# A change to a kernel

A Trainium2 kernel in Tile for eight cores. Each change is traced through the code before it is run; then its result is given, and at the end why.

## The inputs

From the reference program:

~~~python
kernel_name = 'mk_decoder_postln_d1_seqx_r4_1c490b'
~~~

The reference program's inputs, by name, type and shape, before any split over the cores:

~~~text
x: bfloat16 [16, 256, 512]
fside_S2_0: bfloat16 [256]
ctx_2048: bfloat16 [16, 256, 512]
L0_attn_w_norm: bfloat16 [512]
L0_attn_W_in: bfloat16 [2576, 512]
L0_attn_w_conv: bfloat16 [1024, 1, 4]
L0_attn_dt_bias: bfloat16 [16]
L0_attn_A_log: bfloat16 [16]
L0_attn_W_h2i: bfloat16 [1024, 16]
L0_attn_W_out: bfloat16 [512, 1024]
L0_xattn_k: bfloat16 [32, 512]
L0_ffn_W: bfloat16 [512, 512]
L0_ffn_b: bfloat16 [512]
L0_ffn_lora_A: bfloat16 [8, 16, 512]
L0_ffn_lora_B: bfloat16 [8, 512, 16]
L0_ffn_gate_w: bfloat16 [8, 512]
L0_ffn_gate_b: bfloat16 [8]
~~~

## The kernel

This version passes the check below.

~~~python
import numpy as np
import ml_dtypes
import concourse.tile as tile
import concourse.bass as bass
from concourse import mybir
BF = mybir.dt.bfloat16
F32 = mybir.dt.float32
U16 = mybir.dt.uint16
ALU = mybir.AluOpType
ACT = mybir.ActivationFunctionType
N_CORES = 8
def input_shard_spec():
    ax = ("core_a", "core_b", "hbm")
    return {"x": (ax, None, None), "ctx_2048": (ax, None, None)}
def _const_table():
    I = np.eye(128)
    J = I[::-1]
    bo = np.kron(np.eye(16), np.ones((8, 8)))
    sel16 = np.zeros((128, 256))
    for h in range(16):
        sel16[h, h * 16:(h + 1) * 16] = 1.0
    selx = np.zeros((128, 8, 16))
    for c in range(8):
        selx[:64, c, 2 * c] = 1.0 / 64
        selx[64:, c, 2 * c + 1] = 1.0 / 64
    selT = np.zeros((128, 2, 16))
    for p in range(128):
        for t in range(2):
            selT[p, t, t * 8 + p // 16] = 1.0
    t = np.concatenate([I, J, bo, 2 * I, sel16, selx.reshape(128, -1), selT.reshape(128, -1), np.repeat(I, 2, axis=1)], axis=1)
    return t.astype(ml_dtypes.bfloat16)
def kernel(tc, ins, outs):
    nc = tc.nc
    out = outs[0]
    x_d, ctx_d = ins["x"], ins["ctx_2048"]
    tabn = _const_table()
    ncol = tabn.shape[1]
    tab_d = nc.inline_tensor(tabn, name="ctab")
    iota_d = nc.inline_tensor(np.tile(np.arange(8, dtype=np.float32), (128, 1)), name="iota8")
    kpad_d = nc.dram_tensor("kpad", [32, 640], BF)
    import contextlib
    es = contextlib.ExitStack()
    with es:
        wp = es.enter_context(tc.sbuf_pool(name="w", bufs=1))
        ps = es.enter_context(tc.psum_pool(name="ps", bufs=1))
        BUFS = dict(pj=3, cv=1, mm=1, acc=2, tr=1)
        TAG = dict(pbc="pj", pxi="pj", pz="pj", pdt="pj", pcv="cv", pyi="cv", pxm="mm", pgr="mm", py="mm", pdr="mm", pgk="mm",
                   pY="pj", pr1="acc", po="acc", pf="acc")
        def psum(name, dt=F32, shape=(128, 512)):
            t = TAG.get(name, "tr")
            return ps.tile(list(shape), dt, name=name, tag=t, bufs=BUFS[t])
        krev = wp.tile([32, 640], BF, name="krev")
        nc.gpsimd.memset(krev[:], 0.0)
        grow = wp.tile([1, 136], BF, name="grow")
        nc.gpsimd.memset(grow[:], 0.0)
        warm = wp.tile([128, 512], BF, name="warm")
        nc.vector.memset(warm[:], 0.0)
        nc.scalar.preload_act_table_set("natural_log_exp_and_others")
        x_sb = wp.tile([128, 4, 512], BF, name="x_sb")
        xr = x_d.rearrange("b (s p) d -> s p b d", p=128)
        xv = x_sb[:].rearrange("p (b s) d -> s p b d", s=2)
        tab = wp.tile([128, ncol], BF, name="tab")
        wn = wp.tile([128, 512], BF, name="wn")
        WiT = wp.tile([128, 4, 2576], BF, name="WiT")
        Wi = ins["L0_attn_W_in"]
        def wi(a, n):
            nc.sync.dma_start_transpose(out=WiT[:, :, a:a + n], in_=Wi[a:a + n, :])
        nc.sync.dma_start(out=xv[0], in_=xr[0])
        nc.scalar.dma_start(out=tab[:], in_=tab_d[:, :])
        nc.scalar.dma_start(out=wn[:], in_=bass.AP(tensor=ins["L0_attn_w_norm"], offset=0, ap=[[0, 128], [1, 512]]))
        nc.sync.dma_start(out=xv[1], in_=xr[1])
        wi(2048, 528)
        wcv = wp.tile([128, 8, 4], BF, name="wcv")
        nc.scalar.dma_start(out=wcv[:], in_=ins["L0_attn_w_conv"].rearrange("(c p) o k -> p c (o k)", p=128))
        dtb = wp.tile([16, 1], BF, name="dtb")
        nc.scalar.dma_start(out=dtb[:], in_=ins["L0_attn_dt_bias"][:].unsqueeze(1))
        alog = wp.tile([128, 2], BF, name="alog")
        for t in range(2):
            nc.scalar.dma_start(out=alog[:, t:t + 1], in_=bass.AP(tensor=ins["L0_attn_A_log"], offset=8 * t, ap=[[1, 8], [0, 16], [1, 1]]))
        for q in range(4):
            wi(1024 + 256 * q, 256)
        kraw = wp.tile([32, 512], BF, name="kraw")
        nc.sync.dma_start(out=kraw[:], in_=ins["L0_xattn_k"][:, :])
        wi(0, 512)
        wi(512, 512)
        wh = wp.tile([128, 8, 16], BF, name="wh")
        nc.sync.dma_start(out=wh[:], in_=ins["L0_attn_W_h2i"].rearrange("(c p) h -> p c h", p=128))
        WoT = wp.tile([128, 8, 512], BF, name="WoT")
        nc.sync.dma_start_transpose(out=WoT[:], in_=ins["L0_attn_W_out"][:, :])
        WfT = wp.tile([128, 4, 512], BF, name="WfT")
        nc.sync.dma_start_transpose(out=WfT[:], in_=ins["L0_ffn_W"][:, :])
        GA = wp.tile([128, 4, 144], BF, name="GA")
        nc.sync.dma_start_transpose(out=GA[:, :, 0:128], in_=ins["L0_ffn_lora_A"].rearrange("e r d -> (e r) d"))
        ctx = wp.tile([128, 4, 512], BF, name="ctx")
        nc.sync.dma_start(out=ctx[:], in_=ctx_d.rearrange("b (s p) d -> p (b s) d", p=128))
        I = tab[:, 0:128]
        J = tab[:, 128:256]
        BO = tab[:, 256:384]
        I2 = tab[:, 384:512]
        SEL16 = tab[0:16, 512:768]
        SELX = tab[:, 768:896].rearrange("p (c m) -> p c m", c=8)
        IP = tab[:, 928:1184].rearrange("p (a b) -> p a b", b=2)
        SELT = tab[:, 896:928].rearrange("p (c m) -> p c m", c=2)
        nc.gpsimd.tensor_copy(out=krev[:, 0:512], in_=kraw[:, ::-1])
        nc.sync.dma_start(out=kpad_d[:, :], in_=krev[:])
        tp = es.enter_context(tc.sbuf_pool(name="tp", bufs=3))
        Tg = []
        for g in range(4):
            Tt = tp.tile([128, 8, 512], BF, name="T")
            Tg.append(Tt)
            nc.sync.dma_start(out=Tt[:],
                              in_=bass.AP(tensor=kpad_d, offset=g * 8 * 640, ap=[[1, 128], [640, 8], [1, 512]]))
            if g == 1:
                skip = wp.tile([128, 2], BF, name="skip")
                nc.sync.dma_start(out=skip[:], in_=ins["fside_S2_0"].rearrange("(s p) -> p s", p=128))
                gw = wp.tile([8, 512], BF, name="gw")
                nc.sync.dma_start(out=gw[:], in_=ins["L0_ffn_gate_w"][:, :])
                brow = wp.tile([1, 512], BF, name="brow")
                nc.sync.dma_start(out=brow[:], in_=ins["L0_ffn_b"][:].unsqueeze(0))
                nc.sync.dma_start(out=grow[:, 128:136], in_=ins["L0_ffn_gate_b"][:].unsqueeze(0))
                lBn = wp.tile([128, 4, 8, 16], BF, name="lBn")
                for t in range(4):
                    nc.sync.dma_start(out=lBn[:, t], in_=ins["L0_ffn_lora_B"][:, t * 128:(t + 1) * 128, :].rearrange("e p r -> p e r"))
                iota = wp.tile([128, 8], F32, name="iota")
                nc.sync.dma_start(out=iota[:], in_=iota_d[:, :])
        ones = wp.tile([1, 128], BF, name="ones")
        nc.vector.memset(ones[:], 1.0)
        mhalf = wp.tile([128, 4], F32, name="mhalf")
        nc.gpsimd.memset(mhalf[:], -0.5)
        pwarm = psum("pwarm")
        for i in range(14):
            nc.tensor.matmul(pwarm[:], warm[:, 0:128], warm[:], start=True, stop=True)
        sp = es.enter_context(tc.sbuf_pool(name="s", bufs=2))
        xnT = wp.tile([128, 4, 2, 2, 128], BF, name="xnT")
        epsr = wp.tile([128, 1], F32, name="epsr")
        nc.vector.memset(epsr[:], 1.1920929e-07)
        def rms(p):
            ss = sp.tile([128, 2], F32, name="ss")
            pt = psum("ptx", BF, (128, 4, 2, 128))
            xws = []
            for b in range(2):
                junk = sp.tile([128, 512], BF, name="junk", tag="mine0", bufs=1)
                nc.scalar.activation(out=junk[:], in_=x_sb[:, b * 2 + p], func=ACT.Square, accum_out=ss[:, b:b + 1])
                xw = sp.tile([128, 512], BF, name="xw", tag="xx", bufs=4)
                nc.vector.tensor_tensor(out=xw[:], in0=x_sb[:, b * 2 + p], in1=wn[:], op=ALU.mult)
                xws.append(xw)
            lns = sp.tile([128, 2], F32, name="lns")
            nc.scalar.activation(out=lns[:], in_=ss[:], func=ACT.Ln, scale=1.0 / 512, bias=epsr[:])
            rst = sp.tile([128, 2], F32, name="rst")
            nc.scalar.activation(out=rst[:], in_=lns[:], func=ACT.Exp, scale=-0.5)
            for b in range(2):
                xn = sp.tile([128, 512], BF, name="xn", tag="xx", bufs=4)
                nc.vector.tensor_scalar(out=xn[:], in0=xws[b][:], scalar1=rst[:, b:b + 1], scalar2=None, op0=ALU.mult)
                for kt in range(4):
                    nc.tensor.transpose(pt[:, kt, b], xn[:, kt * 128:(kt + 1) * 128], I)
            nc.vector.tensor_copy(out=xnT[:, :, p], in_=pt[:])
        rms(0)
        rms(1)
        dtb32 = wp.tile([16, 1], F32, name="dtb32")
        nc.vector.tensor_copy(out=dtb32[:], in_=dtb[:])
        nA = wp.tile([128, 2], F32, name="nA")
        nc.scalar.activation(out=nA[:], in_=alog[:], func=ACT.Exp)
        nc.vector.tensor_scalar(out=nA[:], in0=nA[:], scalar1=-1.0, scalar2=None, op0=ALU.mult)
        pdt = psum("pdt", F32, (128, 512))
        for kt in range(4):
            nc.tensor.matmul(pdt[0:16, :], WiT[:, kt, 2048:2064], xnT[:, kt].rearrange("p a b t -> p (a b t)"), start=(kt == 0), stop=(kt == 3))
        dab = wp.tile([16, 512], F32, name="dab")
        nc.scalar.activation(out=dab[:], in_=pdt[0:16, :], func=ACT.Abs, bias=dtb32[:])
        nc.scalar.activation(out=dab[:], in_=dab[:], func=ACT.Exp, scale=-1.0)
        nc.scalar.activation(out=dab[:], in_=dab[:], func=ACT.Ln, bias=1.0)
        drl = wp.tile([16, 512], F32, name="drl")
        nc.vector.tensor_scalar(out=drl[:], in0=pdt[0:16, :], scalar1=dtb32[:], scalar2=0.0, op0=ALU.add, op1=ALU.max)
        dt16 = wp.tile([16, 512], BF, name="dt16")
        nc.vector.tensor_tensor(out=dt16[:], in0=drl[:], in1=dab[:], op=ALU.add)
        dA = wp.tile([128, 2, 2, 2, 128], F32, name="dA")
        for t in range(2):
            pd = psum("pdr")
            nc.tensor.matmul(pd[:], SEL16[:, t * 128:(t + 1) * 128], dt16[:], start=True, stop=True)
            nc.scalar.activation(out=dA[:, t].rearrange("p a b t -> p (a b t)"), in_=pd[:], func=ACT.Exp, scale=nA[:, t:t + 1])
        dg = wp.tile([128, 128, 32], BF, name="dg")
        wcp = wcv[:].rearrange("p c k -> p (c k)").rearrange("p (a b) -> p a b", b=2)
        nc.vector.tensor_tensor(out=dg[:].rearrange("p m (a b) -> p m a b", b=2), in0=IP.unsqueeze(2).broadcast_to([128, 128, 16, 2]),
                                in1=wcp.unsqueeze(1).broadcast_to([128, 128, 16, 2]), op=ALU.mult)
        whT = wp.tile([16, 8, 128], BF, name="whT")
        pw = psum("pw", BF, (128, 8, 128))
        for c in range(8):
            nc.tensor.transpose(pw[0:16, c], wh[:, c], I)
        nc.scalar.copy(out=whT[:], in_=pw[0:16])
        ctxT = wp.tile([128, 2, 4, 128, 2], BF, name="ctxT")
        ctxR = wp.tile([128, 2, 4, 128, 2], BF, name="ctxR")
        skip32 = wp.tile([128, 2], F32, name="skip32")
        nc.vector.tensor_copy(out=skip32[:], in_=skip[:])
        BOs = wp.tile([128, 2, 128], BF, name="BOs")
        for s_ in range(2):
            nc.gpsimd.tensor_scalar(out=BOs[:, s_], in0=BO, scalar1=skip32[:, s_:s_ + 1], scalar2=None, op0=ALU.mult)
        def ctx_setup(s):
            pc = psum("pc", BF, (128, 4, 2, 128))
            for b in range(2):
                for kt in range(4):
                    nc.tensor.transpose(pc[:, kt, b], ctx[:, b * 2 + s, kt * 128:(kt + 1) * 128], I)
            nc.scalar.copy(out=ctxT[:, s].rearrange("p k t b -> p k b t"), in_=pc[:])
            for hf in range(2):
                pr = psum("pr")
                nc.tensor.matmul(pr[:], J, ctxT[:, s, 2 * hf:2 * hf + 2].rearrange("p k t b -> p (k t b)"), start=True, stop=True)
                nc.scalar.copy(out=ctxR[:, s, 2 * hf:2 * hf + 2].rearrange("p k t b -> p (k t b)"), in_=pr[:])
        lB = wp.tile([128, 512], BF, name="lB")
        def ffn_setup():
            pg = psum("pg", BF, (128, 4, 8))
            for kt in range(4):
                nc.tensor.transpose(pg[:, kt], gw[:, kt * 128:(kt + 1) * 128], tab[0:8, 0:8])
            nc.vector.tensor_copy(out=GA[:, :, 128:136], in_=pg[:])
            pl = psum("pl", BF, (128, 4, 128))
            for t in range(4):
                nc.tensor.transpose(pl[:, t], lBn[:, t].rearrange("p e r -> p (e r)"), I)
            nc.vector.tensor_copy(out=lB[:], in_=pl[:].rearrange("p a b -> p (a b)"))
        xiS = wp.tile([128, 8, 2, 259], BF, name="xiS")
        nc.gpsimd.memset(xiS[:, :, :, 0:3], 0.0)
        hst = [wp.tile([128, 2, 2, 128], F32, name=f"hst{p}") for p in range(2)]
        outg = [nc.dram_tensor(f"outg{tt}", [8, 128, 512], BF) for tt in range(4)]
        kvp = es.enter_context(tc.sbuf_pool(name="kvp", bufs=1))
        st = es.enter_context(tc.sbuf_pool(name="st", bufs=4))
        def layernorm(pb, dst):
            s6 = st.tile([128, 6], F32, name="s6")
            nc.vector.bn_stats(out=s6[:], in_=pb[:])
            mv = st.tile([128, 2], F32, name="mv")
            nc.vector.bn_aggr(out=mv[:], in_=s6[:])
            rs = st.tile([128, 1], F32, name="rs")
            nc.vector.tensor_scalar(out=rs[:], in0=mv[:, 1:2], scalar1=1e-5, scalar2=None, op0=ALU.add)
            rs2 = st.tile([128, 1], F32, name="rs2")
            nc.gpsimd.tensor_tensor(out=rs2[:], in0=rs[:], in1=mhalf[:, 0:1], op=ALU.pow)
            nm = st.tile([128, 1], F32, name="nm")
            nc.vector.tensor_scalar(out=nm[:], in0=mv[:, 0:1], scalar1=rs2[:], scalar2=-1.0, op0=ALU.mult, op1=ALU.mult)
            nc.scalar.activation(out=dst, in_=pb[:], func=ACT.Identity, scale=rs2[:], bias=nm[:])
        def mamba(p):
            xn = xnT[:, :, p].rearrange("p k b t -> p k (b t)")
            BC = []
            for which in range(2):
                pb = psum("pbc", F32, (128, 2, 256))
                for t in range(2):
                    c0 = 2064 + which * 256 + t * 128
                    for kt in range(4):
                        nc.tensor.matmul(pb[:, t], WiT[:, kt, c0:c0 + 128], xn[:, kt], start=(kt == 0), stop=(kt == 3))
                sb = sp.tile([128, 2, 256], BF, name=f"bc{which}")
                nc.scalar.copy(out=sb[:], in_=pb[:])
                BC.append(sb)
            pxm = psum("pxm")
            xsl = []
            for c2 in range(4):
                pb = psum("pxi", F32, (128, 2, 2, 128))
                for j in range(2):
                    c0 = 1024 + (c2 * 2 + j) * 128
                    for kt in range(4):
                        nc.tensor.matmul(pb[:, j].rearrange("p b t -> p (b t)"), WiT[:, kt, c0:c0 + 128], xn[:, kt], start=(kt == 0), stop=(kt == 3))
                nc.scalar.copy(out=xiS[:, 2 * c2:2 * c2 + 2, :, 3 + 128 * p:131 + 128 * p], in_=pb[:])
                pv = psum("pcv", F32, (128, 2, 2, 128))
                for j in range(2):
                    c = c2 * 2 + j
                    for k in range(4):
                        nc.tensor.matmul(pv[:, j], dg[:, :, c * 4 + k], xiS[:, c, :, 128 * p + k:128 * p + k + 128], start=(k == 0), stop=(k == 3))
                xs = sp.tile([128, 2, 256], BF, name="xs", bufs=4)
                xsl.append(xs)
                nc.scalar.activation(out=xs[:].rearrange("p c t -> p (c t)"), in_=pv[:].rearrange("p c b t -> p (c b t)"), func=ACT.Silu)
            for c in range(8):
                nc.tensor.matmul(pxm[0:16, 0:256], SELX[:, c], xsl[c // 2][:, c % 2], start=(c == 0), stop=(c == 7))
            g16 = sp.tile([16, 256], BF, name="g16")
            nc.vector.tensor_tensor(out=g16[:], in0=pxm[0:16, 0:256], in1=dt16[:, 256 * p:256 * p + 256], op=ALU.mult)
            pgr = psum("pgr", F32, (128, 2, 256))
            for t in range(2):
                nc.tensor.matmul(pgr[:, t], SEL16[:, t * 128:(t + 1) * 128], g16[:], start=True, stop=True)
            u = sp.tile([128, 2, 256], F32, name="u", bufs=1)
            nc.vector.tensor_tensor(out=u[:], in0=pgr[:], in1=BC[0][:], op=ALU.mult)
            for t in range(2):
                for b in range(2):
                    init = 0.0 if p == 0 else hst[0][:, t, b, 127:128]
                    nc.vector.tensor_tensor_scan(out=hst[p][:, t, b], data0=dA[:, t, p, b], data1=u[:, t, b * 128:(b + 1) * 128],
                                                 initial=init, op0=ALU.mult, op1=ALU.add)
            hc = sp.tile([128, 2, 256], BF, name="hc")
            nc.vector.tensor_tensor(out=hc[:], in0=hst[p][:].rearrange("p a b t -> p a (b t)"), in1=BC[1][:], op=ALU.mult)
            py = psum("py")
            for t in range(2):
                nc.tensor.matmul(py[0:16, 0:256], SELT[:, t], hc[:, t], start=(t == 0), stop=(t == 1))
            y16 = sp.tile([16, 256], BF, name="y16")
            nc.scalar.copy(out=y16[:], in_=py[0:16, 0:256])
            zs = sp.tile([128, 8, 256], BF, name="zs")
            yz = zs
            for c2 in range(4):
                pb = psum("pz", F32, (128, 2, 256))
                for j in range(2):
                    c0 = (c2 * 2 + j) * 128
                    for kt in range(4):
                        nc.tensor.matmul(pb[:, j], WiT[:, kt, c0:c0 + 128], xn[:, kt], start=(kt == 0), stop=(kt == 3))
                nc.scalar.activation(out=zs[:, 2 * c2:2 * c2 + 2], in_=pb[:], func=ACT.Silu)
            for c2 in range(4):
                pyi = psum("pyi", F32, (128, 2, 256))
                for j in range(2):
                    nc.tensor.matmul(pyi[:, j], whT[:, c2 * 2 + j], y16[:], start=True, stop=True)
                nc.vector.tensor_tensor(out=yz[:, 2 * c2:2 * c2 + 2], in0=pyi[:], in1=zs[:, 2 * c2:2 * c2 + 2], op=ALU.mult)
            vs = []
            for b in range(2):
                pr = psum("pr1")
                nc.tensor.matmul(pr[:], I2, x_sb[:, b * 2 + p], start=True, stop=False)
                for c in range(8):
                    nc.tensor.matmul(pr[:], yz[:, c, b * 128:(b + 1) * 128], WoT[:, c], start=False, stop=(c == 7))
                v = sp.tile([128, 512], BF, name=f"v{b}")
                layernorm(pr, v[:])
                vs.append(v)
            return vs
        def hyena(p, vs):
            pt = psum("pvt", BF, (128, 4, 2, 128))
            for b in range(2):
                for kt in range(4):
                    nc.tensor.transpose(pt[:, kt, b], vs[b][:, kt * 128:(kt + 1) * 128], I)
            vT = sp.tile([128, 4, 128, 2], BF, name="vT")
            nc.scalar.copy(out=vT[:].rearrange("p k t b -> p k b t"), in_=pt[:])
            sk = []
            for b in range(2):
                tt = b * 2 + p
                w = sp.tile([128, 512], BF, name="wsk", tag="xx", bufs=4)
                nc.gpsimd.tensor_tensor(out=w[:], in0=vs[b][:], in1=ctx[:, tt], op=ALU.mult)
                pg = psum("pgk")
                nc.tensor.matmul(pg[:], BOs[:, p], w[:], start=True, stop=True)
                s = sp.tile([128, 512], BF, name=f"sk{b}", bufs=1)
                nc.vector.tensor_tensor(out=s[:], in0=pg[:], in1=ctx[:, tt], op=ALU.mult)
                sk.append(s)
            kv = kvp.tile([128, 4, 16, 128], BF, name="kv")
            for h0 in (0, 8):
                for mb in range(4):
                    t0 = slice(h0 * 8, h0 * 8 + 64)
                    i0 = vT[:, mb, t0].rearrange("p (h i) b -> p h i b", i=8).unsqueeze(3).broadcast_to([128, 8, 8, 8, 2])
                    i1 = ctxT[:, p, mb, t0].rearrange("p (h j) b -> p h j b", j=8).unsqueeze(2).broadcast_to([128, 8, 8, 8, 2])
                    nc.vector.tensor_tensor(out=kv[:, mb, h0:h0 + 8].rearrange("p h (i j b) -> p h i j b", i=8, j=8), in0=i0, in1=i1, op=ALU.mult)
            P = kvp.tile([128, 4, 8, 16, 16], BF, name="P")
            for hg in range(4):
                Y = sp.tile([128, 4, 4, 128], BF, name="Y")
                for h4 in range(4):
                    h = hg * 4 + h4
                    py = psum("pY", F32, (128, 4, 128))
                    for d in range(4):
                        nc.tensor.matmul(py[:, d:4], Tg[p * 2 + h // 8][:, h % 8, 384 - 128 * d:512 - 128 * d], kv[:, 0:4 - d, h], start=(d == 0), stop=(d == 3))
                    nc.scalar.copy(out=Y[:, :, h4], in_=py[:])
                for lb in range(4):
                    in1 = ctxR[:, p, lb, hg * 32:hg * 32 + 32].rearrange("p (h i) b -> p h i b", i=8).unsqueeze(3).broadcast_to([128, 4, 8, 8, 2])
                    nc.vector.tensor_tensor(
                        out=P[:, lb, :, hg * 4:hg * 4 + 4].rearrange("p i h (j b) -> p h i j b", b=2),
                        in0=Y[:, lb].rearrange("p h (i j b) -> p h i j b", i=8, j=8), in1=in1, op=ALU.mult)
            x3 = []
            for b in range(2):
                po = psum("po")
                nc.tensor.matmul(po[:], I, vs[b][:], start=True, stop=False)
                nc.tensor.matmul(po[:], I, sk[b][:], start=False, stop=False)
                for lb in range(4):
                    for i in range(8):
                        lhsT = P[:, lb, i].rearrange("p h (j b) -> p (h j) b", b=2)[:, :, b]
                        nc.tensor.matmul(po[:, lb * 128:(lb + 1) * 128], lhsT, J, start=False, stop=(lb == 3 and i == 7))
                o = sp.tile([128, 512], BF, name=f"x3{b}")
                layernorm(po, o[:])
                x3.append(o)
            return x3
        def ffn(p, b, x3, cc):
            tt = b * 2 + p
            pt = psum("pt3", BF, (128, 4, 128))
            for kt in range(4):
                nc.tensor.transpose(pt[:, kt], x3[:, kt * 128:(kt + 1) * 128], I)
            x3T = sp.tile([128, 4, 128], BF, name="x3T")
            nc.scalar.copy(out=x3T[:], in_=pt[:])
            pga = psum("pga")
            for kt in range(4):
                nc.tensor.matmul(pga[:, 0:136], x3T[:, kt], GA[:, kt, 0:136], start=(kt == 0), stop=False)
            nc.tensor.matmul(pga[:, 0:136], ones[:], grow[:], start=False, stop=True)
            pf = psum("pf")
            nc.tensor.matmul(pf[:], I, x3[:], start=True, stop=False)
            nc.tensor.matmul(pf[:], ones[:], brow[:], start=False, stop=False)
            for kt in range(4):
                nc.tensor.matmul(pf[:], x3T[:, kt], WfT[:, kt], start=False, stop=False)
            lg = st.tile([128, 8], F32, name="lg")
            nc.vector.tensor_copy(out=lg[:], in_=pga[:, 128:136])
            mx = st.tile([128, 8], F32, name="mx")
            nc.vector.max(out=mx[:], in_=lg[:])
            ix = st.tile([128, 8], U16, name="ix")
            nc.vector.max_index(out=ix[:], in_max=mx[:], in_values=lg[:])
            ixf = st.tile([128, 2], F32, name="ixf")
            nc.vector.tensor_copy(out=ixf[:], in_=ix[:, 0:2])
            df = st.tile([128, 1], F32, name="df")
            nc.vector.tensor_tensor(out=df[:], in0=mx[:, 0:1], in1=mx[:, 1:2], op=ALU.subtract)
            th = st.tile([128, 1], F32, name="th")
            nc.scalar.activation(out=th[:], in_=df[:], func=ACT.Tanh, scale=0.5)
            g = st.tile([128, 2], F32, name="g")
            nc.vector.tensor_scalar(out=g[:, 0:1], in0=th[:], scalar1=0.5, scalar2=0.5, op0=ALU.mult, op1=ALU.add)
            nc.vector.tensor_scalar(out=g[:, 1:2], in0=th[:], scalar1=-0.5, scalar2=0.5, op0=ALU.mult, op1=ALU.add)
            ga = st.tile([128, 8], F32, name="ga")
            nc.vector.tensor_scalar(out=ga[:], in0=iota[:], scalar1=ixf[:, 0:1], scalar2=g[:, 0:1], op0=ALU.is_equal, op1=ALU.mult)
            gb = st.tile([128, 8], F32, name="gb")
            nc.vector.tensor_scalar(out=gb[:], in0=iota[:], scalar1=ixf[:, 1:2], scalar2=g[:, 1:2], op0=ALU.is_equal, op1=ALU.mult)
            gs = st.tile([128, 8], F32, name="gs")
            nc.vector.tensor_tensor(out=gs[:], in0=ga[:], in1=gb[:], op=ALU.add)
            xa = sp.tile([128, 8, 16], BF, name="xa")
            nc.vector.tensor_tensor(out=xa[:], in0=pga[:, 0:128].rearrange("p (e r) -> p e r", e=8), in1=gs[:].unsqueeze(2).broadcast_to([128, 8, 16]), op=ALU.mult)
            pxt = psum("pxt", BF, (128, 128))
            nc.tensor.transpose(pxt[:], xa[:].rearrange("p e r -> p (e r)"), I)
            xaT = sp.tile([128, 128], BF, name="xaT")
            nc.scalar.copy(out=xaT[:], in_=pxt[:])
            nc.tensor.matmul(pf[:], xaT[:], lB[:], start=False, stop=True)
            mine = sp.tile([128, 512], BF, name=f"mine{b}", tag=f"mine{b}", bufs=1)
            layernorm(pf, mine[:])
            inc = cc.remote_dma_broadcast_einops(outg[tt][:], mine[:], remote_sem=cc.sems[tt], repeat="R p f -> S R p f")
            cc.wait_inc(cc.sems[tt], inc, acquire=[outg[tt][:]])
            nc.sync.dma_start(out=out.rearrange("(r b) (s p) d -> b s r p d", b=2, p=128)[b, p], in_=outg[tt][:])
        v0 = mamba(0)
        ctx_setup(0)
        v1 = mamba(1)
        x30 = hyena(0, v0)
        ctx_setup(1)
        ffn_setup()
        x31 = hyena(1, v1)
        with tc.collective(replica_groups=[list(range(8))], shared_outs=[o[:] for o in outg], sems=4) as cc:
            for b in range(2):
                ffn(0, b, x30[b], cc)
            for b in range(2):
                ffn(1, b, x31[b], cc)
~~~

## The check

Each version is built for the chip and then run in the instruction-level simulator with its race detector on. The run must end, and the outputs must be finite and agree with the reference within bounds. A version can fail by a data race, a semaphore race, a deadlock, NaN or inf, wrong values, a read of memory that it has not written, or a refusal by the build. The simulator fills memory that was never written with NaN and refuses most reads of bytes that still belong to an earlier tile. Tile gives a tile its slot at its first write; tiles of one tag take their slots in the order in which the code first writes them, while other ready work may be reordered; a deadlock over slots is found when the kernel is built.

## Change 1, to the kernel above

~~~diff
--- before.py
+++ after.py
@@ -27,7 +27,7 @@
     for p in range(128):
         for t in range(2):
             selT[p, t, t * 8 + p // 16] = 1.0
-    t = np.concatenate([I, J, bo, 2 * I, sel16, selx.reshape(128, -1), selT.reshape(128, -1), np.repeat(I, 2, axis=1)], axis=1)
+    t = np.concatenate([I, selx.reshape(128, -1), selT.reshape(128, -1), J, bo, 2 * I, sel16, np.repeat(I, 2, axis=1)], axis=1)
     return t.astype(ml_dtypes.bfloat16)
 def kernel(tc, ins, outs):
     nc = tc.nc
@@ -66,41 +66,42 @@
         def wi(a, n):
             nc.sync.dma_start_transpose(out=WiT[:, :, a:a + n], in_=Wi[a:a + n, :])
         nc.sync.dma_start(out=xv[0], in_=xr[0])
-        nc.scalar.dma_start(out=tab[:], in_=tab_d[:, :])
-        nc.scalar.dma_start(out=wn[:], in_=bass.AP(tensor=ins["L0_attn_w_norm"], offset=0, ap=[[0, 128], [1, 512]]))
+        nc.sync.dma_start(out=wn[:], in_=bass.AP(tensor=ins["L0_attn_w_norm"], offset=0, ap=[[0, 128], [1, 512]]))
+        nc.sync.dma_start(out=tab[:, 0:288], in_=tab_d[:, 0:288])
+        wi(2048, 528)
         nc.sync.dma_start(out=xv[1], in_=xr[1])
-        wi(2048, 528)
         wcv = wp.tile([128, 8, 4], BF, name="wcv")
-        nc.scalar.dma_start(out=wcv[:], in_=ins["L0_attn_w_conv"].rearrange("(c p) o k -> p c (o k)", p=128))
+        nc.gpsimd.dma_start(out=wcv[:], in_=ins["L0_attn_w_conv"].rearrange("(c p) o k -> p c (o k)", p=128))
         dtb = wp.tile([16, 1], BF, name="dtb")
-        nc.scalar.dma_start(out=dtb[:], in_=ins["L0_attn_dt_bias"][:].unsqueeze(1))
+        nc.gpsimd.dma_start(out=dtb[:], in_=ins["L0_attn_dt_bias"][:].unsqueeze(1))
         alog = wp.tile([128, 2], BF, name="alog")
         for t in range(2):
-            nc.scalar.dma_start(out=alog[:, t:t + 1], in_=bass.AP(tensor=ins["L0_attn_A_log"], offset=8 * t, ap=[[1, 8], [0, 16], [1, 1]]))
-        for q in range(4):
-            wi(1024 + 256 * q, 256)
+            nc.gpsimd.dma_start(out=alog[:, t:t + 1], in_=bass.AP(tensor=ins["L0_attn_A_log"], offset=8 * t, ap=[[1, 8], [0, 16], [1, 1]]))
+        wi(1024, 256)
+        wi(1280, 256)
+        nc.sync.dma_start(out=tab[:, 288:ncol], in_=tab_d[:, 288:ncol])
+        wi(1536, 256)
+        wi(1792, 256)
         kraw = wp.tile([32, 512], BF, name="kraw")
         nc.sync.dma_start(out=kraw[:], in_=ins["L0_xattn_k"][:, :])
         wi(0, 512)
         wi(512, 512)
         wh = wp.tile([128, 8, 16], BF, name="wh")
         nc.sync.dma_start(out=wh[:], in_=ins["L0_attn_W_h2i"].rearrange("(c p) h -> p c h", p=128))
+        ctx = wp.tile([128, 4, 512], BF, name="ctx")
+        nc.sync.dma_start(out=ctx[:], in_=ctx_d.rearrange("b (s p) d -> p (b s) d", p=128))
         WoT = wp.tile([128, 8, 512], BF, name="WoT")
         nc.sync.dma_start_transpose(out=WoT[:], in_=ins["L0_attn_W_out"][:, :])
         WfT = wp.tile([128, 4, 512], BF, name="WfT")
-        nc.sync.dma_start_transpose(out=WfT[:], in_=ins["L0_ffn_W"][:, :])
         GA = wp.tile([128, 4, 144], BF, name="GA")
-        nc.sync.dma_start_transpose(out=GA[:, :, 0:128], in_=ins["L0_ffn_lora_A"].rearrange("e r d -> (e r) d"))
-        ctx = wp.tile([128, 4, 512], BF, name="ctx")
-        nc.sync.dma_start(out=ctx[:], in_=ctx_d.rearrange("b (s p) d -> p (b s) d", p=128))
         I = tab[:, 0:128]
-        J = tab[:, 128:256]
-        BO = tab[:, 256:384]
-        I2 = tab[:, 384:512]
-        SEL16 = tab[0:16, 512:768]
-        SELX = tab[:, 768:896].rearrange("p (c m) -> p c m", c=8)
+        SELX = tab[:, 128:256].rearrange("p (c m) -> p c m", c=8)
+        SELT = tab[:, 256:288].rearrange("p (c m) -> p c m", c=2)
+        J = tab[:, 288:416]
+        BO = tab[:, 416:544]
+        I2 = tab[:, 544:672]
+        SEL16 = tab[0:16, 672:928]
         IP = tab[:, 928:1184].rearrange("p (a b) -> p a b", b=2)
-        SELT = tab[:, 896:928].rearrange("p (c m) -> p c m", c=2)
         nc.gpsimd.tensor_copy(out=krev[:, 0:512], in_=kraw[:, ::-1])
         nc.sync.dma_start(out=kpad_d[:, :], in_=krev[:])
         tp = es.enter_context(tc.sbuf_pool(name="tp", bufs=3))
@@ -111,6 +112,8 @@
             nc.sync.dma_start(out=Tt[:],
                               in_=bass.AP(tensor=kpad_d, offset=g * 8 * 640, ap=[[1, 128], [640, 8], [1, 512]]))
             if g == 1:
+                nc.sync.dma_start_transpose(out=WfT[:], in_=ins["L0_ffn_W"][:, :])
+                nc.sync.dma_start_transpose(out=GA[:, :, 0:128], in_=ins["L0_ffn_lora_A"].rearrange("e r d -> (e r) d"))
                 skip = wp.tile([128, 2], BF, name="skip")
                 nc.sync.dma_start(out=skip[:], in_=ins["fside_S2_0"].rearrange("(s p) -> p s", p=128))
                 gw = wp.tile([8, 512], BF, name="gw")
@@ -128,7 +131,7 @@
         mhalf = wp.tile([128, 4], F32, name="mhalf")
         nc.gpsimd.memset(mhalf[:], -0.5)
         pwarm = psum("pwarm")
-        for i in range(14):
+        for i in range(18):
             nc.tensor.matmul(pwarm[:], warm[:, 0:128], warm[:], start=True, stop=True)
         sp = es.enter_context(tc.sbuf_pool(name="s", bufs=2))
         xnT = wp.tile([128, 4, 2, 2, 128], BF, name="xnT")
@@ -154,7 +157,10 @@
                 for kt in range(4):
                     nc.tensor.transpose(pt[:, kt, b], xn[:, kt * 128:(kt + 1) * 128], I)
             nc.vector.tensor_copy(out=xnT[:, :, p], in_=pt[:])
-        rms(0)
+        with tc.high_priority():
+            rms(0)
+        for i in range(4):
+            nc.tensor.matmul(pwarm[:], warm[:, 0:128], warm[:], start=True, stop=True)
         rms(1)
         dtb32 = wp.tile([16, 1], F32, name="dtb32")
         nc.vector.tensor_copy(out=dtb32[:], in_=dtb[:])
@@ -179,8 +185,10 @@
             nc.scalar.activation(out=dA[:, t].rearrange("p a b t -> p (a b t)"), in_=pd[:], func=ACT.Exp, scale=nA[:, t:t + 1])
         dg = wp.tile([128, 128, 32], BF, name="dg")
         wcp = wcv[:].rearrange("p c k -> p (c k)").rearrange("p (a b) -> p a b", b=2)
-        nc.vector.tensor_tensor(out=dg[:].rearrange("p m (a b) -> p m a b", b=2), in0=IP.unsqueeze(2).broadcast_to([128, 128, 16, 2]),
-                                in1=wcp.unsqueeze(1).broadcast_to([128, 128, 16, 2]), op=ALU.mult)
+        for q in range(4):
+            qs = slice(32 * q, 32 * q + 32)
+            nc.vector.tensor_tensor(out=dg[:, qs].rearrange("p m (a b) -> p m a b", b=2), in0=IP[:, qs].unsqueeze(2).broadcast_to([128, 32, 16, 2]),
+                                    in1=wcp.unsqueeze(1).broadcast_to([128, 32, 16, 2]), op=ALU.mult)
         whT = wp.tile([16, 8, 128], BF, name="whT")
         pw = psum("pw", BF, (128, 8, 128))
         for c in range(8):
@@ -216,7 +224,6 @@
         xiS = wp.tile([128, 8, 2, 259], BF, name="xiS")
         nc.gpsimd.memset(xiS[:, :, :, 0:3], 0.0)
         hst = [wp.tile([128, 2, 2, 128], F32, name=f"hst{p}") for p in range(2)]
-        outg = [nc.dram_tensor(f"outg{tt}", [8, 128, 512], BF) for tt in range(4)]
         kvp = es.enter_context(tc.sbuf_pool(name="kvp", bufs=1))
         st = es.enter_context(tc.sbuf_pool(name="st", bufs=4))
         def layernorm(pb, dst):
@@ -224,10 +231,8 @@
             nc.vector.bn_stats(out=s6[:], in_=pb[:])
             mv = st.tile([128, 2], F32, name="mv")
             nc.vector.bn_aggr(out=mv[:], in_=s6[:])
-            rs = st.tile([128, 1], F32, name="rs")
-            nc.vector.tensor_scalar(out=rs[:], in0=mv[:, 1:2], scalar1=1e-5, scalar2=None, op0=ALU.add)
             rs2 = st.tile([128, 1], F32, name="rs2")
-            nc.gpsimd.tensor_tensor(out=rs2[:], in0=rs[:], in1=mhalf[:, 0:1], op=ALU.pow)
+            nc.gpsimd.tensor_scalar(out=rs2[:], in0=mv[:, 1:2], scalar1=1e-5, scalar2=-0.5, op0=ALU.add, op1=ALU.pow)
             nm = st.tile([128, 1], F32, name="nm")
             nc.vector.tensor_scalar(out=nm[:], in0=mv[:, 0:1], scalar1=rs2[:], scalar2=-1.0, op0=ALU.mult, op1=ALU.mult)
             nc.scalar.activation(out=dst, in_=pb[:], func=ACT.Identity, scale=rs2[:], bias=nm[:])
@@ -305,13 +310,23 @@
                 layernorm(pr, v[:])
                 vs.append(v)
             return vs
-        def hyena(p, vs):
+        def prep(p, vs):
             pt = psum("pvt", BF, (128, 4, 2, 128))
             for b in range(2):
                 for kt in range(4):
                     nc.tensor.transpose(pt[:, kt, b], vs[b][:, kt * 128:(kt + 1) * 128], I)
             vT = sp.tile([128, 4, 128, 2], BF, name="vT")
             nc.scalar.copy(out=vT[:].rearrange("p k t b -> p k b t"), in_=pt[:])
+            return vT
+        def mkkv(p, vT, hf):
+            kv = kvp.tile([128, 4, 8, 128], BF, name="kv", bufs=2)
+            for mb in range(4):
+                t0 = slice(hf * 64, hf * 64 + 64)
+                i0 = vT[:, mb, t0].rearrange("p (h i) b -> p h i b", i=8).unsqueeze(3).broadcast_to([128, 8, 8, 8, 2])
+                i1 = ctxT[:, p, mb, t0].rearrange("p (h j) b -> p h j b", j=8).unsqueeze(2).broadcast_to([128, 8, 8, 8, 2])
+                nc.vector.tensor_tensor(out=kv[:, mb].rearrange("p h (i j b) -> p h i j b", i=8, j=8), in0=i0, in1=i1, op=ALU.mult)
+            return kv
+        def skip_term(p, vs):
             sk = []
             for b in range(2):
                 tt = b * 2 + p
@@ -322,27 +337,22 @@
                 s = sp.tile([128, 512], BF, name=f"sk{b}", bufs=1)
                 nc.vector.tensor_tensor(out=s[:], in0=pg[:], in1=ctx[:, tt], op=ALU.mult)
                 sk.append(s)
-            kv = kvp.tile([128, 4, 16, 128], BF, name="kv")
-            for h0 in (0, 8):
-                for mb in range(4):
-                    t0 = slice(h0 * 8, h0 * 8 + 64)
-                    i0 = vT[:, mb, t0].rearrange("p (h i) b -> p h i b", i=8).unsqueeze(3).broadcast_to([128, 8, 8, 8, 2])
-                    i1 = ctxT[:, p, mb, t0].rearrange("p (h j) b -> p h j b", j=8).unsqueeze(2).broadcast_to([128, 8, 8, 8, 2])
-                    nc.vector.tensor_tensor(out=kv[:, mb, h0:h0 + 8].rearrange("p h (i j b) -> p h i j b", i=8, j=8), in0=i0, in1=i1, op=ALU.mult)
-            P = kvp.tile([128, 4, 8, 16, 16], BF, name="P")
-            for hg in range(4):
+            return sk
+        def conv(p, hf, kv, P):
+            for hg in (2 * hf, 2 * hf + 1):
                 Y = sp.tile([128, 4, 4, 128], BF, name="Y")
                 for h4 in range(4):
-                    h = hg * 4 + h4
+                    h = (hg * 4 + h4) % 8
                     py = psum("pY", F32, (128, 4, 128))
                     for d in range(4):
-                        nc.tensor.matmul(py[:, d:4], Tg[p * 2 + h // 8][:, h % 8, 384 - 128 * d:512 - 128 * d], kv[:, 0:4 - d, h], start=(d == 0), stop=(d == 3))
+                        nc.tensor.matmul(py[:, d:4], Tg[p * 2 + hf][:, h, 384 - 128 * d:512 - 128 * d], kv[:, 0:4 - d, h], start=(d == 0), stop=(d == 3))
                     nc.scalar.copy(out=Y[:, :, h4], in_=py[:])
                 for lb in range(4):
                     in1 = ctxR[:, p, lb, hg * 32:hg * 32 + 32].rearrange("p (h i) b -> p h i b", i=8).unsqueeze(3).broadcast_to([128, 4, 8, 8, 2])
                     nc.vector.tensor_tensor(
                         out=P[:, lb, :, hg * 4:hg * 4 + 4].rearrange("p i h (j b) -> p h i j b", b=2),
                         in0=Y[:, lb].rearrange("p h (i j b) -> p h i j b", i=8, j=8), in1=in1, op=ALU.mult)
+        def isum(p, vs, sk, P):
             x3 = []
             for b in range(2):
                 po = psum("po")
@@ -384,15 +394,16 @@
             nc.vector.tensor_tensor(out=df[:], in0=mx[:, 0:1], in1=mx[:, 1:2], op=ALU.subtract)
             th = st.tile([128, 1], F32, name="th")
             nc.scalar.activation(out=th[:], in_=df[:], func=ACT.Tanh, scale=0.5)
-            g = st.tile([128, 2], F32, name="g")
-            nc.vector.tensor_scalar(out=g[:, 0:1], in0=th[:], scalar1=0.5, scalar2=0.5, op0=ALU.mult, op1=ALU.add)
-            nc.vector.tensor_scalar(out=g[:, 1:2], in0=th[:], scalar1=-0.5, scalar2=0.5, op0=ALU.mult, op1=ALU.add)
             ga = st.tile([128, 8], F32, name="ga")
-            nc.vector.tensor_scalar(out=ga[:], in0=iota[:], scalar1=ixf[:, 0:1], scalar2=g[:, 0:1], op0=ALU.is_equal, op1=ALU.mult)
+            nc.vector.tensor_scalar(out=ga[:], in0=iota[:], scalar1=ixf[:, 0:1], scalar2=0.5, op0=ALU.is_equal, op1=ALU.mult)
             gb = st.tile([128, 8], F32, name="gb")
-            nc.vector.tensor_scalar(out=gb[:], in0=iota[:], scalar1=ixf[:, 1:2], scalar2=g[:, 1:2], op0=ALU.is_equal, op1=ALU.mult)
+            nc.vector.tensor_scalar(out=gb[:], in0=iota[:], scalar1=ixf[:, 1:2], scalar2=0.5, op0=ALU.is_equal, op1=ALU.mult)
+            gp = st.tile([128, 8], F32, name="gp")
+            nc.vector.tensor_tensor(out=gp[:], in0=ga[:], in1=gb[:], op=ALU.add)
+            gd = st.tile([128, 8], F32, name="gd")
+            nc.vector.tensor_tensor(out=gd[:], in0=ga[:], in1=gb[:], op=ALU.subtract)
             gs = st.tile([128, 8], F32, name="gs")
-            nc.vector.tensor_tensor(out=gs[:], in0=ga[:], in1=gb[:], op=ALU.add)
+            nc.vector.scalar_tensor_tensor(out=gs[:], in0=gd[:], scalar=th[:], in1=gp[:], op0=ALU.mult, op1=ALU.add)
             xa = sp.tile([128, 8, 16], BF, name="xa")
             nc.vector.tensor_tensor(out=xa[:], in0=pga[:, 0:128].rearrange("p (e r) -> p e r", e=8), in1=gs[:].unsqueeze(2).broadcast_to([128, 8, 16]), op=ALU.mult)
             pxt = psum("pxt", BF, (128, 128))
@@ -402,18 +413,36 @@
             nc.tensor.matmul(pf[:], xaT[:], lB[:], start=False, stop=True)
             mine = sp.tile([128, 512], BF, name=f"mine{b}", tag=f"mine{b}", bufs=1)
             layernorm(pf, mine[:])
-            inc = cc.remote_dma_broadcast_einops(outg[tt][:], mine[:], remote_sem=cc.sems[tt], repeat="R p f -> S R p f")
-            cc.wait_inc(cc.sems[tt], inc, acquire=[outg[tt][:]])
-            nc.sync.dma_start(out=out.rearrange("(r b) (s p) d -> b s r p d", b=2, p=128)[b, p], in_=outg[tt][:])
+            inc = cc.remote_dma_broadcast_einops(outg[tt], mine[:], remote_sem=cc.sems[tt], repeat="R p f -> S p R f")
+            cc.wait_inc(cc.sems[tt], inc, acquire=[outg[tt]])
+            nc.sync.dma_start(out=out.rearrange("(r b) (s p) d -> b s p r d", b=2, p=128)[b, p], in_=outg[tt])
         v0 = mamba(0)
         ctx_setup(0)
+        vT0 = prep(0, v0)
+        kv0 = [mkkv(0, vT0, 0), mkkv(0, vT0, 1)]
+        sk0 = skip_term(0, v0)
         v1 = mamba(1)
-        x30 = hyena(0, v0)
         ctx_setup(1)
+        vT1 = prep(1, v1)
+        P0 = kvp.tile([128, 4, 8, 16, 16], BF, name="P")
+        conv(0, 0, kv0[0], P0)
+        kv1 = [mkkv(1, vT1, 0)]
+        conv(0, 1, kv0[1], P0)
+        x30 = isum(0, v0, sk0, P0)
+        kv1.append(mkkv(1, vT1, 1))
+        sk1 = skip_term(1, v1)
         ffn_setup()
-        x31 = hyena(1, v1)
-        with tc.collective(replica_groups=[list(range(8))], shared_outs=[o[:] for o in outg], sems=4) as cc:
+        og0 = wp.tile([128, 4, 2576], BF, name="og0", tag="WiT")
+        og0v = og0[:].rearrange("p a b -> p (a b)")[:, 0:8192].rearrange("p (t r f) -> p t r f", t=2, r=8)
+        og1 = wp.tile([128, 128, 32], BF, name="og1", tag="dg")
+        og2 = wp.tile([128, 8, 512], BF, name="og2", tag="WoT")
+        outg = [og0v[:, 0], og1[:].rearrange("p (r a) b -> p r (a b)", r=8), og0v[:, 1], og2[:]]
+        with tc.collective(replica_groups=[list(range(8))], shared_outs=outg, sems=4) as cc:
             for b in range(2):
                 ffn(0, b, x30[b], cc)
+            P1 = kvp.tile([128, 4, 8, 16, 16], BF, name="P")
+            conv(1, 0, kv1[0], P1)
+            conv(1, 1, kv1[1], P1)
+            x31 = isum(1, v1, sk1, P1)
             for b in range(2):
                 ffn(1, b, x31[b], cc)
~~~

### Trace

**Step 1. Hunks in order.**
- `_const_table`: column order changes; the views of `tab` are renumbered.
- Loads: `tab` arrives in two DMAs (0:288, 288:ncol). `wcv`, `dtb` and `alog` move to the gpsimd queue. `ctx` moves earlier; `WfT` and `GA` move into the `g == 1` branch.
- Warm-up: 18 matmuls into `pwarm`, then 4 more after `rms(0)`, which is now under `tc.high_priority()`. PSUM tag `tr`, 1 buffer.
- `dg`: built in four slices.
- `outg`: DRAM tensors removed; later SBUF views of tiles tagged `WiT`, `dg`, `WoT`.
- `layernorm`: `rs` removed; gpsimd `tensor_scalar` with add, pow.
- `hyena` split into `prep`, `mkkv`, `skip_term`, `conv`, `isum`; `kv` halved with 2 buffers.
- Gate: `g` removed; `gp`, `gd` and `scalar_tensor_tensor` added.
- Broadcast layout becomes `S p R f`; the final order is interleaved, with `conv(1, ...)` inside the collective.

**Step 2. Table columns.** Widths in the new order are 128, 128, 32, 128, 128, 128, 256, 256. Starts are 0, 128, 256, 288, 416, 544, 672, 928, and the end is 1184. The views are I 0:128, SELX 128:256, SELT 256:288, J 288:416, BO 416:544, I2 544:672, SEL16 672:928, IP 928:1184. All eight agree. The two DMAs meet at 288 and no view straddles that column, so every view is covered by one written piece. `tab[0:8, 0:8]` is still a corner of I.

**Step 3. Moved loads.** `WfT` and `GA` are first read in `ffn`, traced much later; `GA[:, :, 128:136]` is filled by `ffn_setup`. Each tile is created before its DMA is traced. The gpsimd loads cast nothing: BF tiles carry the same source tensors as before. The zero step in the `alog` pattern is on a source, where repetition is allowed. WfT, GA and the other transposes all issue from `nc.sync`, hence one transposing stream.

**Step 4. `pwarm`.** Does the late use of `pwarm` close a cycle on tag `tr`? First writes run: `pwarm`, `ptx` of `rms(0)`, `ptx` of `rms(1)`. `ptx` needs the only slot, so it needs all 22 warm matmuls finished. The four late ones read `warm` and write `pwarm`; neither depends on `rms(0)`. A release depends on all accessors, and other ready work may pass the blocked transposes. The four can therefore issue before the first `ptx` transpose, and high priority cannot make a slotless transpose ready. No edge runs from `rms(0)` to them, so there is no cycle; only the intended interleaving is lost. Nothing reads `pwarm`, and each matmul has `start=True`.

**Step 5. `dg`.** For q=0 `qs` is 0:32, for q=2 64:96, for q=3 96:128. `IP[:, qs]` is [128,32,2], expanded to [128,32,16,2]; the output slice is [128,32,32] viewed as [128,32,16,2]. The four slices cover 128 rows before the diagonal weights are read.

**Step 6. `layernorm` and gate.** `rs2 = (var + 1e-5)^-0.5` uses SBUF fp32 operands on gpsimd, no PSUM, and the same pow op; its result equals the former two instructions. For the gate, `ga` = 0.5 at the top index and `gb` = 0.5 at the second. `gs = (ga-gb)*th + (ga+gb)` gives 0.5+0.5·th and 0.5-0.5·th, as before. All its inputs are SBUF tiles at partition 0, so the quadrant hazard does not arise.

**Step 7. `kv` and `P`.** `kv` slots: kv0[0] slot 0, kv0[1] slot 1, kv1[0] reuses the first after `conv(0,0)`, kv1[1] the second after `conv(0,1)`. In the code, `mkkv(1, vT1, 0)` follows `conv(0,0)` and the append follows `conv(0,1)`, so each wait is on earlier work. Bytes: two of 4·8·128·2 = 8192 replace one of 16384.
Index check: for hg=2, h4=0, hf=1, h = 8 % 8 = 0, `Tg[p*2+1][:, 0]` pairs with half-1 `kv[:, :, 0]`, whose `t0` is 64:128. hg=3, h4=3 gives h=7. These match the old h//8, h%8.
`P0` is last read in `isum(0)`; `P1` is first written in `conv(1,0)`, later. `sk0`, `sk1` have one buffer each; `skip_term(1)` follows `isum(0)`, so their readers come first.

**Step 8. T ring and PSUM order.** Tg[3] needs a slot from Tg[0], whose last read is `conv(0,0)`; its inputs are Tg[0], kv0[0] and ctxR of p=0. `acc` runs pr1×4, po×2, pf×2, po×2, pf×2, and each release comes from its own layernorm. `pgk` of p=0 now precedes `pxm` of `mamba(1)` on `mm`; its inputs are `v0`, `ctx` and `BOs`, none from `mamba(1)`. No cycle appears.

**Step 9. Receive shapes.** `og0` holds 4·2576 = 10304 elements per partition; 0:8192 splits as 2·8·512. `og1` is 128·32 = 4096 = 8·(16·32) contiguous. `og2` is 8·512. The order [og0v0, og1, og0v1, og2] under tt = b*2+p gives p=0: tt 0 and 2, the two halves of og0; p=1: tt 1 and 3, og1 and og2. Each view is [128,8,512], matching `S p R f` per destination and the output view `b s p r d` after [b, p]. Both orders pair rank R with r.

**Step 10. Reuse of weight memory by peers.** Last readers are `mamba(1)`: `WiT` in the z matmuls, `dg` in its convolution, `WoT` in its projection. All are traced before the og tiles, with the same shape and tag, so a local write waits for their release. Can a peer write earlier than this core finishes `mamba(1)`? The outs are named in `shared_outs=outg`, and the collective has ready signals for which peers wait. Whether each signal waits for the slot release is in the builder, not in the printed lines. No printed line bypasses it.
The read side has `cc.wait_inc(..., acquire=[outg[tt]])` before the output DMA, one semaphore per tt. The unused tail of og0 is never read.

**Step 11. Transposes against remote writes.** A remote write now lands in SBUF, where overlap with a crossbar transpose is the hang the Trainium skill describes under debugging hangs. On the sending side, WfT and GA must have landed before `ffn(0)` can produce `mine`, and Tile keeps transposes apart from remote sends. For arrivals at a slower core, only the ready signal stands in the way; the transposes are early loads ahead of the g=2 table, while `WiT` is released after `mamba(1)`. Overlap looks unlikely.

**Step 12. Weighing.** Columns, slots, indices and algebra close. The riskiest access is the peers' write into the bytes of `WiT`, `dg` and `WoT`, closed by `shared_outs=outg` with the tag reuse and by the `acquire`. Should that fail, a data race is the likely form; the `pwarm` slot is the second concern. The forecast is a pass.

Verdict before the run: it passes the check (chance of passing: 69 in 100).

### Result

The version was refused by the build.

~~~text
AssertionError: tensor_scalar on nc.gpsimd: op0=add and op1=pow must each be one of bypass, add, subtract, mult, max, min, is_equal, is_gt, is_ge, is_le, is_lt, the Pool engine's TENSOR_SCALAR op set (neuron-cc: NCC_IXCG966 "Instruction engine check failed (Pool)"; a bit-vector op pair is a Vector-engine-only form there, NCC_IBIR766). not_equal and the bit-vector ops run on nc.vector.tensor_scalar; divide, pow, mod and abs_max on neither engine's tensor_scalar
~~~

## Trying a fix

The message names `tensor_scalar on nc.gpsimd` with `op0=add` and `op1=pow`. That is the `rs2` line which the change put into `layernorm`: `scalar1=1e-5, scalar2=-0.5, op0=ALU.add, op1=ALU.pow`. The Pool set in the message holds `add` but not `pow`, and its last clause allows `pow` on neither engine's `tensor_scalar`, so moving the line to `nc.vector` would not help. Step 6 took the form as legal because the former `tensor_tensor` used the same op. The repair has to supply the add and the power in separate instructions: a Vector `tensor_scalar` for the add and the earlier Pool `tensor_tensor` with `mhalf` for the power. The sum can stay in `mv[:, 1:2]`, which nothing else reads, so the removed `rs` tile stays removed. The other Pool `tensor_scalar`, for `BOs`, uses only `mult` and is legal.

~~~diff
--- before.py
+++ after.py
@@ -233,5 +233,6 @@
             nc.vector.bn_aggr(out=mv[:], in_=s6[:])
             rs2 = st.tile([128, 1], F32, name="rs2")
-            nc.gpsimd.tensor_scalar(out=rs2[:], in0=mv[:, 1:2], scalar1=1e-5, scalar2=-0.5, op0=ALU.add, op1=ALU.pow)
+            nc.vector.tensor_scalar(out=mv[:, 1:2], in0=mv[:, 1:2], scalar1=1e-5, scalar2=None, op0=ALU.add)
+            nc.gpsimd.tensor_tensor(out=rs2[:], in0=mv[:, 1:2], in1=mhalf[:, 0:1], op=ALU.pow)
             nm = st.tile([128, 1], F32, name="nm")
             nc.vector.tensor_scalar(out=nm[:], in0=mv[:, 0:1], scalar1=rs2[:], scalar2=-1.0, op0=ALU.mult, op1=ALU.mult)
~~~

Both instructions use operation forms that the passing kernel used, and the values are the same. The in-place add touches one column, `mean` in column 0 is untouched, and no SBUF tile is added: `st` keeps 15 tags, as in the passing kernel. The refusal came before later stages, so the late `pwarm` matmuls, the SBUF receive views and the reuse of `WiT`, `dg` and `WoT` by peers remain untested. They carry most of the risk; a pass is somewhat more likely. Chance of passing: 66 in 100.

The patched version passed the check.

The pass confirms the cause and shows that the other hunks, among them the late `pwarm` matmuls and the SBUF receive views, hold together under this check; none was tested alone, and the patched version was not run on a chip. The patch cures the fault. It gives up the fold of add and power into one Pool instruction, and keeps `rs` removed. The add and the Pool power are not the only possible repair, although the try says that the repair has to supply them: `rms` forms a power of -0.5 with an `ACT.Ln` activation that has a bias and an `ACT.Exp` activation with `scale=-0.5`. That form was not run here in `layernorm`.

## Why change 1 failed

An ALU op is legal for one engine in one instruction form, not for the engine as a whole. The build's message gives that rule for the Pool engine's `tensor_scalar`. Before the change these lines were safe because the Vector engine did the add and the Pool engine did the power as a `tensor_tensor`, a form the build accepts. `mhalf` and its memset had stayed in the failing version, so the exponent operand was still there for the repair.

On a chip. The build refuses this version, so no program exists and nothing reaches a chip.

The trace in hindsight. Step 6 went wrong. It met the right instruction and wrote "SBUF fp32 operands on gpsimd, no PSUM, and the same pow op; its result equals the former two instructions". That checked memory, dtype and algebra, but not the instruction form. The diff showed the difference: the removed line is `nc.gpsimd.tensor_tensor` and the new one is `nc.gpsimd.tensor_scalar`. The one other gpsimd `tensor_scalar` line in the printed code, in the `BOs` loop, uses only `ALU.mult`, and no other `tensor_scalar` on any engine uses `pow`. The passing code therefore gave no support for the new form. The printed code does not list the Pool set; the message does.

Step 12 ranked the peers' writes into reused weight memory first and `pwarm` second. The patched version keeps both and passes, so neither was a fault under this check. The column, slot and index counts of steps 2, 7 and 9 hold on recount.

To carry over. When a change moves an ALU op into another instruction form, such as `pow` from gpsimd `tensor_tensor` to `tensor_scalar`, check that engine's op set for the new form; equal algebra and legal memory do not show that the build accepts it.
